# A change to a kernel

A Trainium2 kernel in raw Bass. Each change is traced through the code before it is run; then its result is given, and at the end why.

## The inputs

From the reference program:

~~~python
kernel_name = 'mk_xattn_ffn_d2_seqx_r8_7a8386'
~~~

The reference program's inputs, by name, type and shape:

~~~text
x: float32 [8, 128, 128]
ctx_768: float32 [8, 128, 96]
L0_xattn_Wq: float32 [128, 512]
L0_xattn_Wk: float32 [96, 512]
L0_xattn_Wv: float32 [96, 512]
L0_xattn_Wo: float32 [512, 128]
L0_xattn_bo: float32 [128]
L0_ffn_Wg: float32 [128, 8]
L0_ffn_W1: float32 [8, 128, 256]
L0_ffn_W2: float32 [8, 128, 256]
L0_ffn_W3: float32 [8, 256, 128]
L1_xattn_Wq: float32 [128, 128]
L1_xattn_bq: float32 [128]
L1_xattn_Wk: float32 [96, 128]
L1_xattn_bk: float32 [128]
L1_xattn_Wv: float32 [96, 128]
L1_xattn_bv: float32 [128]
L1_xattn_Wo: float32 [128, 128]
L1_xattn_bo: float32 [128]
L1_ffn_k0: bool [256, 512]
L1_ffn_k1: bool [512, 512]
L1_ffn_k2: bool [512, 128]
L1_ffn_s0: float32 []
L1_ffn_s1: float32 []
L1_ffn_s2: float32 []
~~~

## The kernel

This version passes the check below. Parts that the changes do not touch are left out, as marked.

~~~python
from contextlib import ExitStack
import concourse.bass as bass
from concourse import mybir
F32 = mybir.dt.float32
F32R = mybir.dt.float32r
I32 = mybir.dt.int32
U32 = mybir.dt.uint32
U8 = mybir.dt.uint8
ALU = mybir.AluOpType
ACT = mybir.ActivationFunctionType
X = mybir.AxisListType.X
P = 128
NB = 8
NP = NB // 2
TG = 512
NT = NB * P // TG
C = 128
CK = 96
# ... lines 19 to 22 left out
E = 8
HID = 256
NH = HID // P
H1, D1 = 16, 8
NG = 4
# ... lines 28 to 32 left out
def f32(ap):
    return ap.bitcast(F32)
def program(nc, a, out):
    with ExitStack() as ctx:
# ... lines 37 to 40 left out
        x_sb = sb("x_sb", [P, NB, C])
# ... lines 42 to 44 left out
        zero = sb("zero", [P, 1])
# ... lines 46 to 50 left out
        meanvar = sb("meanvar", [P, NB, 2])
        ve = sb("ve", [P, NB])
        rs = sb("rs", [P, NB])
        nt = sb("nt", [P, NB])
        nu = sb("nu", [P, NB])
        nm = sb("nm", [P, NB])
        xn = sb("xn", [P, NB, C])
# ... lines 58 to 60 left out
        wq0, wk0, w12 = w_raw[:, 0, :], w_raw[0:CK, 1, :], w_raw
# ... lines 62 to 66 left out
        wo0 = sb("wo0", [P, NC0, C])
# ... lines 68 to 94 left out
        comb = sb("comb", [P, E, NB])
        w12_hi = sb("w12_hi", [P, 2, 2 * HID], F32R)
        w12_lo = sb("w12_lo", [P, 2, 2 * HID], F32R)
        w3 = sb("w3", [P, 2, NH, C])
# ... lines 99 to 104 left out
        bo1 = sb("bo1", [P, C])
# ... lines 106 to 115 left out
        k_st = sb("k_st", [P, NG, NB * P], F32R)
        h_a = sb("h_a", [P, 2, NG, TG], F32R)
        ov = sb("ov", [P, NG * P])
        rsum1 = sb("rsum1", [P, H1])
        o1 = sb("o1", [P, C])
        o1T = sb("o1T", [P, C])
        k0_i = sb("k0_i", [P, 2, F1 // 4], I32)
        k1_i = sb("k1_i", [P, F1 // P, F2 // 4], I32)
        k2_i = sb("k2_i", [P, F2 // P, C // 4], I32)
        k0_u, k1_u, k2_u = (k[:, :, :].bitcast(U8) for k in (k0_i, k1_i, k2_i))
        d0_w = sb("d0_w", [P, F1], F32R)
        d1_w = sb("d1_w", [P, F1 // P, F2], F32R)
        d2_w = sb("d2_w", [P, F2 // P, C], F32R)
# ... lines 129 to 134 stand in the diff
        lgT = kT0[0:E, 3, :]
        v1 = v0[:, :, 0:C]
        v_a = qo[:, :, :, :].rearrange("p z a (b h d) -> p (z a b) h d", h=H1, d=VW)
        k1_hi, k1_lo = (h_a[:, 0, 2 * i:2 * i + 2, :].rearrange("p k n -> p (k n)") for i in range(2))
        q_all = h_c[:, :, :, :].rearrange("p s k n -> p (s k n)").rearrange("p (g n) -> p g n", g=NG)
        top_w = probs[:, :, :, :].rearrange("p s h k -> p s (h k)")[:, :, 0:TG].rearrange("p s (g m) -> p s g m", g=NG)
        q_sh = h_a[:, 0, 0:2, :]
# ... lines 142 to 145 left out
        h_at = {(0, 0): h_a, (0, 1): h_b, (1, 0): h_c, (1, 1): h_a}
        yT = oT[:, :, :]
        fin = v_st[:, :, :]
        ps = ctx.enter_context(nc.psum_tensor("ps", [P, 8, 512], F32))
        D_POOL = (0, 2, 8)
        D_BANK = (1, 0, 2, 3, 4, 5)
        ND = len(D_BANK)
        def lo_count(n):
# ... lines 154 to 165 stand in the diff
            return (W_BANK, 0) if b < NB - 1 else (M0, P)
        ld_x, ld_ctx, ld_v0, ld_w0, ld_w1, ld_d = (sem(n) for n in ("ld_x", "ld_ctx", "ld_v0", "ld_w0", "ld_w1", "ld_d"))
        ld_up = [sem("ld_up0"), sem("ld_up1")]
        ld_down = [sem("ld_down0"), sem("ld_down1")]
        stored = sem("stored")
        const_ok, zeros_ok, split_w0, split_w1, masks = (sem(n) for n in (
# ... lines 172 to 175 left out
        ln_st, ln_mv, ln_nw, ln_seed, ln_rs, ln_nm, ln_xn, ln_ps, ln_hi, ln_lo = (sem(n) for n in (
            "ln_st", "ln_mv", "ln_nw", "ln_seed", "ln_rs", "ln_nm", "ln_xn", "ln_ps", "ln_hi", "ln_lo"))
        xb0, xb1 = sem("xb0"), sem("xb1")
        a_q_ps, a_qe, a_qo, a_s, a_max, a_exp, a_pt_ps, a_pt_v, a_pt_a, a_o, a_rs, a_norm, a_oT, a_wo, a_x = (
            sem("a_" + n) for n in ("q_ps", "qe", "qo", "s", "max", "exp", "pt_ps", "pt_v", "pt_a", "o", "rs", "norm",
# ... lines 181 to 183 left out
        b_hi, b_lo, b_h, b_g, b_silu, b_u, b_y, b_acc = (
# ... lines 185 to 193 left out
        A = a
# ... lines 195 to 202 left out
        def _(sp):
            sp.dma_start(ctx_sb[:, :, :], A["ctx_768"].rearrange("b t c -> t b c")).then_inc(ld_ctx, 16)
            sp.dma_start(wv0[:, :], A["L0_xattn_Wv"]).then_inc(ld_v0, 16)
            sp.dma_start(x_sb[:, :, :], A["x"].rearrange("b t c -> t b c")).then_inc(ld_x, 16)
            for dst, src in ((wk0, A["L0_xattn_Wk"]), (wq0, A["L0_xattn_Wq"]),
                             (wo0[:, :, :], A["L0_xattn_Wo"].rearrange("(k p) c -> p k c", p=P)),
                             (bo0[:, :], row(A["L0_xattn_bo"], P)), (wg[:, :], A["L0_ffn_Wg"])):
                sp.dma_start(dst, src).then_inc(ld_w0, 16)
            for dst, src in ((wq1[:, :], A["L1_xattn_Wq"]), (wk1[0:CK, :], A["L1_xattn_Wk"]),
                             (wk1[CK:CK1, :], row(A["L1_xattn_bk"], 1)), (wv1[0:CK, :], A["L1_xattn_Wv"]),
                             (wv1[CK:CK1, :], row(A["L1_xattn_bv"], 1)), (bq1[:, :], row(A["L1_xattn_bq"], 2)),
                             (wo1[:, :], A["L1_xattn_Wo"]), (bo1[:, :], row(A["L1_xattn_bo"], P))):
                sp.dma_start(dst, src).then_inc(ld_w1, 16)
            for dst, src in ((k0_i[:, :, :], A["L1_ffn_k0"].rearrange("(k p) c -> p k c", p=P)),
                             (k1_i[:, :, :], A["L1_ffn_k1"].rearrange("(k p) c -> p k c", p=P)),
                             (k2_i[:, :, :], A["L1_ffn_k2"].rearrange("(k p) c -> p k c", p=P)),
                             (scale[:, 0:1], row(A["L1_ffn_s0"], P)), (scale[:, 1:2], row(A["L1_ffn_s1"], P)),
                             (scale[:, 2:3], row(A["L1_ffn_s2"], P))):
                sp.dma_start(dst, src).then_inc(ld_d, 16)
# ... lines 222 to 239 stand in the diff
            for g in range(NG):
                for p, made in ((0, k1_hi), (1, k1_lo), (2, k1_hi)):
                    sp.dma_start(f32(k_st[p::NS, g, :]), f32(made[32 * g:32 * g + 32, :])).then_inc(k1_st, 16)
            for t in range(NT):
                sp.wait_ge(d_x, t + 1)
                sp.dma_start(out[t * 4:t * 4 + 4].rearrange("b t c -> t b c"),
                             fin[:, t, :].rearrange("p (b c) -> p b c", c=C)).then_inc(stored, 16)
            sp.wait_ge(stored, 16 * NT)
        @block.gpsimd
        def _(pool):
            step = [0]
            def chain(ins):
                step[0] += 1
# ... lines 253 to 259 stand in the diff
                chain(pool.tensor_tensor(h, h, v, ALU.mult))
                chain(pool.tensor_scalar(z, h, -10.0 / 3, None, ALU.add))
                chain(pool.tensor_tensor(z, z, h, ALU.mult))
                chain(pool.tensor_scalar(z, z, 5.0, None, ALU.add))
                chain(pool.tensor_tensor(y, z, y, ALU.mult))
                chain(pool.tensor_tensor(h, y, y, ALU.mult))
                chain(pool.tensor_tensor(h, h, v, ALU.mult))
                chain(pool.tensor_scalar(h, h, -0.5 * 0.375 ** 3, 1.5 * 0.375, ALU.mult, ALU.add))
                pool.tensor_tensor(y, h, y, ALU.mult).then_inc(ln_rs, 1)
            def ln_scale(s, t):
                pool.wait_ge(ln_rs, s)
                for b in range(4 * t, 4 * t + 4):
                    pool.tensor_scalar(xn[:, b, :], x_sb[:, b, :], meanvar[:, b, 0:1], rs[:, b:b + 1],
                                       ALU.subtract, ALU.mult).then_inc(ln_xn, 1)
            pool.memset(f32(ones[:, :]), 1.0).then_inc(const_ok, 1)
            chain(pool.memset(ident[:, :], 0.0))
            chain(pool.memset(zero[:, :], 0.0))
# ... lines 277 to 285 left out
            for w, hi, lo in ((wk0, wk0_hi, wk0_lo), (wq0, wq0_hi, wq0_lo)):
                rows = w.shape[0]
                chain(pool.tensor_copy(hi[0:rows, :], w))
                pool.tensor_tensor(lo[0:rows, :], w, f32(hi[0:rows, :]), ALU.subtract).then_inc(split_w0, 1)
            pool.wait_ge(ld_x, 16)
            for b in range(NB):
                pool.wait_ge(ln_xn, b + 1)
                pool.tensor_tensor(x_sb[:, b, :], x_sb[:, b, :], bo0[:, :], ALU.add).then_inc(xb0, 1)
            pool.wait_ge(ld_w1, 16 * 8)
            def split_repeated(w, hi, lo):
                chain(pool.tensor_copy(stacked(hi), repeated(w)))
                chain(pool.tensor_tensor(stacked(lo), repeated(w), stacked(f32(hi)), ALU.subtract))
                chain(pool.memset(stacked(f32(hi))[:, :, NS - 1, :], 0.0))
                pool.memset(stacked(f32(lo))[:, :, NS - 1, :], 0.0).then_inc(split_w1, 1)
            pool.wait_ge(k0_ps, NC0 * NT)
            chain(pool.tensor_copy(wk1_hi[:, 0:C], wk1[:, :]))
            pool.tensor_tensor(wk1_lo[:, 0:C], wk1[:, :], f32(wk1_hi[:, 0:C]), ALU.subtract).then_inc(split_w1, 1)
# ... lines 303 to 316 stand in the diff
            pool.tensor_scalar(d1_w[:, :, :], k1_u[:, :, :], 2.0, -1.0, ALU.mult, ALU.add).then_inc(d_w, 1)
            pool.tensor_scalar(d2_w[:, :, :], k2_u[:, :, :], 2.0, -1.0, ALU.mult, ALU.add).then_inc(d_w, 1)
            pool.wait_ge(a_q_ps, 2 * NP)
            split_repeated(wq1, wq1_hi, wq1_lo)
            ln_root(1, 0)
            pool.wait_ge(a_wo, NB)
            for buf in range(2):
                split_expert(2 + buf, buf)
# ... lines 325 to 346 stand in the diff
                pool.wait_ge(d_relu_a, n // 2 + 1)
                h = h_at[layer, t]
                pool.tensor_tensor(h[:, 1, m, :], relu[:, n % ND, :], f32(h[:, 0, m, :]), ALU.subtract).then_inc(d_lo_p, 1)
        @block.tensor
        def _(pe):
            def keep_clock(n, bank):
                for _ in range(2 * n):
                    pe.matmul(ps[:, bank, 0:P], ones[:, 0:1].to_broadcast([P, P]), ones[:, :], start=True, stop=True)
            def keep_busy(n, bank):
                for _ in range(n):
                    pe.matmul(ps[:, bank, :], ones[:, :], ones_r[:, :], start=True, stop=True)
            def split3(dst, w_hi, w_lo, x_hi, x_lo, start=True, stop=True):
                pe.matmul(dst, w_hi, x_hi, start=start, stop=False)
                pe.matmul(dst, w_hi, x_lo, start=False, stop=False)
                return pe.matmul(dst, w_lo, x_hi, start=False, stop=stop)
            def ln_transposes(s, t):
                for k in range(4):
                    pe.wait_ge(ln_xn, NB * s + 4 * t + k + 1)
                    ins = pe.transpose(ps[:, LN_BANK[s][t], k * P:(k + 1) * P], xn[:, 4 * t + k, :], ident[:, :])
                ins.then_inc(ln_ps, 1)
# ... lines 367 to 431 left out
            def a_out(p, j, last):
                bank = (M0 if last else 4) + j
# ... lines 434 to 437 left out
                ins.then_inc(a_wo, 1)
            def a_step(p, first, last):
# ... lines 440 to 447 left out
                else:
                    pe.wait_ge(a_x, p * 2)
                    a_probs_turn(p, 0)
                    for t in range(NT):
                        for b in range(4):
                            bs = (4 * t + b) * P
# ... lines 454 to 468 left out
            pe.wait_ge(ctxT_ok, NT)
# ... lines 470 to 473 left out
            pe.wait_ge(ln_lo, NT)
            pe.wait_ge(ln_hi, NT)
            k0_keys(1, 1, 5)
            a_scores(0, 1)
            k0_keys(1, 2, M0)
            k0_keys(1, 3, M0 + 1)
            a_step(0, True, False)
            for p in range(1, NP - 1):
                a_step(p, False, False)
            a_step(NP - 1, False, True)
            def k1_keys(t):
                sl = slice(t * TG, (t + 1) * TG)
                split3(ps[:, M0 + t, :], wk1_hi[:, 0:C], wk1_lo[:, 0:C], ctxT_hi[:, sl], ctxT_lo[:, sl]).then_inc(k1_ps, 1)
            pe.wait_ge(masks, 10)
# ... lines 488 to 494 stand in the diff
                        pe.wait_ge(b_u, v - 1)
# ... lines 496 to 510 stand in the diff
            pe.wait_ge(v1_ok, NT)
            b_hidden(0, 0, 0)
            gate_logits(0)
            ln_transposes(1, 1)
            pe.wait_ge(split_w1, 4)
            k1_keys(0)
            keep_clock(3, 4)
            pe.wait_ge(ln_lo, 2 * NT)
            gate_logits(1)
            k1_keys(1)
            b_hidden(1, 0, 1, (0,))
            pe.wait_ge(g_lT, NT)
            for b in range(NB):
                ins = pe.transpose(ps[:, 5, b * E:(b + 1) * E], lgT[:, b * P:(b + 1) * P], ident[0:E, 0:E])
            ins.then_inc(g_ps, 1)
            b_hidden(1, 0, 1, (1,))
            def b_pair(i, last):
                b_down(i * 4, 0, 0, i)
                pe.wait_ge(b_lo, i * 2 + 2)
                b_hidden(i * 4 + 2, 1, 0)
                b_down(i * 4 + 1, 1, 0, i)
                b_hidden(i * 4 + 3, 1, 1)
                b_down(i * 4 + 2, 0, 1, i)
                pe.wait_ge(b_lo, i * 2 + 3)
# ... lines 535 to 563 stand in the diff
                pe.matmul(ps[:, bank, :], bq1_s[:, gs], ones_r[:, :], start=False, stop=True).then_inc(c_q_ps, 1)
            def c_scores(b, a):
                if a == 0 and b == 4:
                    pe.wait_ge(c_q, NG * NT)
                if b > 0:
                    pe.wait_ge(c_max, 1 if (b, a) == (1, 0) else 2 * b + a)
                for g in range(NG):
                    if b == 0 and a == 0 and g != 1:
                        pe.wait_ge(c_q, max(g + 1, 2))
                    for r in (2 * a, 2 * a + 1):
                        rows, bs = slice(32 * r, 32 * r + 32), slice(b * P, (b + 1) * P)
                        ins = pe.matmul(ps[:, s_bank(b, a) + r % 2, g * P:(g + 1) * P], q_all[rows, g, bs], k_st[rows, g, bs],
# ... lines 576 to 598 left out
            def c_values(b, a):
                pe.wait_ge(c_exp, 2 * b + a + 1)
                if a == 0:
                    if b == 0:
                        pe.wait_ge(c_v, 1)
                    elif b == 1:
                        pe.wait_ge(c_q, NG * NT)
# ... lines 606 to 612 left out
            def c_tail(b, stage):
                bank = t_bank(b)
                if stage == 0:
                    pe.wait_ge(c_ov, b + 1)
                    if b == 0:
                        pe.wait_ge(c_q, NG * NT - 1)
# ... lines 619 to 623 left out
                elif stage == 1:
                    pe.wait_ge(c_norm, b + 1)
                    pe.transpose(ps[:, bank, 0:P], o1[:, :], ident[:, :]).then_inc(c_oT_ps, 1)
                else:
# ... lines 628 to 633 left out
                    pe.matmul(ps[:, ob, oc:oc + C], o1T[:, :], wo1[:, :], start=True, stop=True).then_inc(c_wo, 1)
            def d_unit(n):
# ... lines 636 to 639 left out
                if layer == 0:
                    pe.wait_ge(ln_lo, 3 * NT + t + 1)
                    pe.wait_ge(ln_hi, 3 * NT + t + 1)
# ... lines 643 to 659 left out
            def c_step(s):
# ... lines 661 to 682 left out
                if s == NB - 1:
                    ln_transposes(3, 0)
# ... lines 685 to 692 left out
                if s <= NB:
                    c_tail(s - 1, 0)
                if s == NB - 1:
                    d_unit(0)
                if s >= 2:
# ... lines 698 to 714 stand in the diff
            for s in range(NB + 2):
                c_step(s)
            keep_busy(6, M0 + 1)
            for n in range(4, len(D_ORDER)):
                d_unit(n)
            for t in range(NT):
                pe.wait_ge(d_yT, t + 1)
                for k in range(4):
                    ins = pe.transpose(ps[:, M0 + t, k * P:(k + 1) * P], yT[:, t, k * P:(k + 1) * P], ident[:, :])
                ins.then_inc(d_yT_ps, 1)
        @block.scalar
        def _(act):
            def table(function):
                act.activation(warm[:, :], zero[:, :], function)
            def ln_hi_copy(s, t):
                act.wait_ge(ln_ps, NT * s + t + 1)
                sl = slice(t * TG, (t + 1) * TG)
                act.activation(xT_hi[:, sl], ps[:, LN_BANK[s][t], :], ACT.Copy).then_inc(ln_hi, 1)
# ... lines 733 to 736 left out
            act.wait_ge(ctxT_f, NT)
# ... lines 738 to 748 left out
            def a_query_copy(n):
                act.wait_ge(a_q_ps, n + 2)
                act.activation(q0[:, 2:4, :], ps[:, M0 + 1, :].rearrange("p (k t) -> p k t", k=2), ACT.Copy,
                               scale=D0 ** -0.5).then_inc(a_qo, 1)
            def a_exp_heads(p, j):
                act.wait_ge(a_max, p * 2 + j + 1)
                for h in range(H0):
                    ins = act.activation(probs[:, j, h, :], ps[:, 2 * j + h % 2, (h // 2) * P:(h // 2 + 1) * P], ACT.Exp,
                                         bias=negmax[:, j, h:h + 1], scale=1.0, accum_out=sums[:, j, h:h + 1])
                ins.then_inc(a_exp, 1)
            def a_oT_copy(p, j):
                act.wait_ge(a_o, p * 2 + j + 1)
                act.activation(oT[:, j, :], ps[:, M0 + j, :], ACT.Copy).then_inc(a_oT, 1)
# ... lines 762 to 766 left out
            def a_step(p, last):
# ... lines 768 to 775 left out
                if last:
                    for k in range(NT):
                        act.wait_ge(v1_ps, k + 1)
                        act.activation(v1[:, 4 * k:4 * k + 4, :], ps[:, k, :].rearrange("p (b c) -> p b c", c=C),
                                       ACT.Copy).then_inc(v1_ok, 1)
                    ln_hi_copy(1, 0)
# ... lines 782 to 784 left out
            act.wait_ge(k0_ps, NC0 + 1)
            act.activation(kT0[:, 0, TG:2 * TG], ps[:, 4, :], ACT.Copy).then_inc(k0_ok_a, 1)
            a_exp_heads(0, 0)
            a_exp_heads(0, 1)
            with act.Fori(0, NP - 1) as p:
# ... lines 790 to 797 stand in the diff
                        act.wait_ge(b_u, v - 1)
                    act.activation(silu[:, c, :], ps[:, c, :], ACT.Silu).then_inc(b_silu, 1)
            def k1_high(t):
                act.wait_ge(k1_ps, t + 1)
                act.activation(k1_hi[:, t * TG:(t + 1) * TG], ps[:, M0 + t, :], ACT.Copy).then_inc(k1_h, 1)
            def gate_copy(t):
                act.wait_ge(g_T, t + 1)
                act.activation(lgT[:, t * TG:(t + 1) * TG], ps[0:E, 5 - t, :], ACT.Copy).then_inc(g_lT, 1)
            b_silu_step(0)
            ln_hi_copy(1, 1)
            gate_copy(0)
            gate_copy(1)
            b_silu_step(1)
            for t in range(NT):
                k1_high(t)
# ... lines 813 to 826 stand in the diff
                    act.wait_ge(c_q, n - 1)
                elif n == 0:
# ... lines 829 to 837 stand in the diff
                               scale=D1 ** -0.5).then_inc(c_exp, 1)
            def c_tail(b, stage):
                if stage == 0:
                    act.wait_ge(c_o, 2 * b + 2)
                    act.activation(ov[:, :], ps[:, M0 + b % 2, :], ACT.Copy).then_inc(c_ov, 1)
                else:
                    act.wait_ge(c_oT_ps, b + 1)
                    act.activation(o1T[:, :], ps[:, t_bank(b), 0:P], ACT.Copy).then_inc(c_oT, 1)
            def c_step(s):
                if s < NB:
                    c_exp_half(s, 0)
                if s <= 1:
                    c_query_signed(NG + 2 * s)
                if s == 1:
                    c_query_signed(NG + 3)
# ... lines 853 to 860 left out
                if s == 0:
                    c_query_signed(NG + 1)
                if s >= NB - 1:
                    d_evacuate(s - NB + 1)
            def d_evacuate(n):
# ... lines 866 to 869 left out
                act.activation(h_at[layer, t][:, 0, m, :], ps[:, D_BANK[n % ND], :], ACT.Relu,
                               scale=scale2[:, layer:layer + 1]).then_inc(d_hi, 1)
                if n % 2 == 0:
                    if n >= ND + 4:
                        m = n - ND
# ... lines 875 to 884 stand in the diff
            for n in range(3, 16):
                d_evacuate(n)
                if n == 5:
                    ln_hi_copy(3, 1)
            for t in range(NT):
                act.wait_ge(d_ps, 16 + t + 1)
                act.activation(yT[:, t, :], ps[:, D_BANK[(16 + t) % ND], :], ACT.Copy, scale=scale[:, 2:3]).then_inc(d_yT, 1)
        @block.vector
        def _(dve):
            nwt = [0]
            def ln_stats(b):
                dve.bn_stats(stats[:, b:b + 1, :].rearrange("p o s -> p (o s)") if isinstance(b, int) else
                             stats[:, bass.ds(b, 1), :].rearrange("p o s -> p (o s)"),
                             x_sb[:, b, :] if isinstance(b, int) else
                             x_sb[:, bass.ds(b, 1), :].rearrange("p o c -> p (o c)")).then_inc(ln_st, 1)
# ... lines 900 to 903 left out
            def ln_moments(s, t):
                for b in range(4 * t, 4 * t + 4):
                    dve.wait_ge(ln_st, NB * s + b + 1)
                    dve.bn_aggr(meanvar[:, b, :], stats[:, b, :]).then_inc(ln_mv, 1)
            def ln_guess(s, t):
                bs = slice(4 * t, 4 * t + 4)
# ... lines 910 to 915 left out
            def ln_seed_pool(s, t):
                ln_guess(s, t).then_inc(ln_seed, 1)
            def ln_root(s, t):
                ln_seed_only(s, t)
                ln_refine(t)
            def ln_seed_only(s, t):
                newton(ln_guess(s, t))
            def ln_refine(t):
                bs = slice(4 * t, 4 * t + 4)
# ... lines 925 to 931 left out
            def ln_scale(t):
                for b in range(4 * t, 4 * t + 4):
                    dve.tensor_scalar(xn[:, b, :], x_sb[:, b, :], meanvar[:, b, 0:1], rs[:, b:b + 1],
                                      ALU.subtract, ALU.mult).then_inc(ln_xn, 1)
            def ln_low(s, t):
                dve.wait_ge(ln_hi, NT * s + t + 1)
                sl = slice(t * TG, (t + 1) * TG)
                dve.tensor_tensor(xT_lo[:, sl], ps[:, LN_BANK[s][t], :], f32(xT_hi[:, sl]), ALU.subtract).then_inc(ln_lo, 1)
            def stack_masks():
# ... lines 941 to 949 left out
                dve.tensor_scalar(sign[:, :], is_lo[:, :], -2.0, 1.0, ALU.mult, ALU.add).then_inc(masks, 1)
# ... lines 951 to 956 left out
            for t in range(NT):
                dve.wait_ge(ctxT_h, t + 1)
                sl = slice(t * TG, (t + 1) * TG)
                dve.tensor_tensor(ctxT_lo[:, sl], ctxT[:, sl], f32(ctxT_hi[:, sl]), ALU.subtract).then_inc(ctxT_ok, 1)
            ln_root(0, 1)
            ln_scale(1)
            def k0_copy(t, k, bank):
                dve.wait_ge(k0_ps, NC0 * t + k + 1)
                dve.tensor_copy(kT0[:, k, t * TG:(t + 1) * TG], ps[:, bank, :]).then_inc(k0_ok_v, 1)
# ... lines 966 to 968 left out
            def small_weights():
                dve.wait_ge(ld_d, 16 * 6)
                dve.tensor_tensor(d0_w[:, :], k0_u[:, 0, :], k0_u[:, 1, :], ALU.subtract).then_inc(d_w, 1)
                dve.tensor_scalar(scale2[:, :], scale[:, :], 2.0, None, ALU.mult).then_inc(masks, 1)
                dve.wait_ge(masks, 7)
                dve.tensor_scalar(scale2[:, 0:1], scale2[:, 0:1], 2.0, None, ALU.mult).then_inc(masks, 1)
# ... lines 975 to 977 left out
                dve.tensor_tensor(wg_lo[:, :], wg[:, :], f32(wg_hi[:, :]), ALU.subtract).then_inc(masks, 1)
            def stack_bias():
                dve.wait_ge(masks, 10)
                dve.wait_ge(ld_w1, 16 * 8)
                dve.tensor_scalar(bq1_r[:, :], bq1[:, :], sign[0:2, 2:3], None, ALU.mult).then_inc(masks, 1)
                dve.wait_ge(masks, 11)
                dve.scalar_tensor_tensor(bq1_p[:, :], bq1[:, :], is_lo[0:2, 2:3], f32(bq1_r[:, :]), ALU.mult, ALU.add).then_inc(masks, 1)
# ... lines 985 to 987 left out
            def a_query_copy(n):
                dve.wait_ge(a_q_ps, n + 1)
                dve.tensor_scalar(q0[:, 0:2, :], ps[:, M0, :].rearrange("p (k t) -> p k t", k=2), D0 ** -0.5, None,
                                  ALU.mult).then_inc(a_qe, 1)
# ... lines 992 to 999 left out
            def a_normalise(p, j):
# ... lines 1001 to 1003 left out
                dve.tensor_tensor(probs[:, j, :, :], probs[:, j, :, :],
                                  rsum[:, j, :].unsqueeze(2).to_broadcast([P, H0, P]), ALU.mult).then_inc(a_norm, 1)
            def a_residual(p, j, last):
                dve.wait_ge(a_wo, p * 2 + j + 1)
                xs = x_sb[:, bass.ds(p * 2 + j, 1), :].rearrange("p o c -> p (o c)")
                dve.tensor_tensor(xs, ps[:, (M0 if last else 4) + j, 0:C], xs, ALU.add).then_inc(a_x, 1)
            def a_step(p, first, last):
# ... lines 1011 to 1022 left out
                if last:
                    a_probsT_copy(p)
                    dve.wait_ge(ln_rs, 1)
# ... lines 1026 to 1053 left out
            def b_gate(q, slot):
                for c in range(NH):
                    v = q * NH + c
                    dve.wait_ge(b_silu, v + 1)
                    dve.wait_ge(b_g, v + 1)
                    dve.tensor_tensor(uT[:, slot, c, :], ps[:, 2 + c, :], silu[:, c, :], ALU.mult).then_inc(b_u, 1)
            def b_add(q, slot, e, t, before):
                dve.wait_ge(b_y, q + 1)
                dve.wait_ge(b_acc, before)
                for k in range(4):
                    b = 4 * t + k
                    ins = dve.scalar_tensor_tensor(x_sb[:, b, :], ps[:, 4 + slot, k * C:(k + 1) * C],
                                                   comb[:, bass.ds(e, 1), b:b + 1].rearrange("p o b -> p (o b)"),
                                                   x_sb[:, b, :], ALU.mult, ALU.add)
                ins.then_inc(b_acc, 1)
            def k1_low(t):
                dve.wait_ge(k1_h, t + 1)
                sl = slice(t * TG, (t + 1) * TG)
                dve.tensor_tensor(k1_lo[:, sl], ps[:, M0 + t, :], f32(k1_hi[:, sl]), ALU.subtract).then_inc(k1_l, 1)
# ... lines 1073 to 1075 left out
            dve.tensor_copy(lg[:, :, :].rearrange("p b e -> p (b e)"), ps[:, 5, 0:NB * E]).then_inc(g_lg, 1)
# ... lines 1077 to 1083 left out
            dve.tensor_tensor(gd[:, :], top[:, :, 1], top[:, :, 0], ALU.subtract).then_inc(g_d, 1)
            dve.wait_ge(g_idx, NB)
            dve.tensor_copy(topf[:, :, :], topi[:, :, :]).then_inc(g_f, 1)
            b_gate(1, 1)
            dve.wait_ge(g_w, 1)
            dve.tensor_scalar(gw[:, 0, :], gw[:, 1, :], -1.0, 1.0, ALU.mult, ALU.add).then_inc(g_w, 1)
            dve.wait_ge(g_f, 1)
            dve.wait_ge(g_w, 2)
            for k in range(2):
                dve.tensor_tensor(pick[:, k, :, :], iota_e[:, :, :], topf[:, :, k:k + 1].to_broadcast([P, NB, E]),
                                  ALU.is_equal).then_inc(g_pick, 1)
            for k in range(2):
                dve.wait_ge(g_pick, k + 1)
                dve.tensor_tensor(picked[:, k, :, :], pick[:, k, :, :], gw[:, k, :].unsqueeze(2).to_broadcast([P, NB, E]),
                                  ALU.mult).then_inc(g_sel, 1)
            dve.wait_ge(g_sel, 2)
            for t in range(NT):
                bs = slice(4 * t, 4 * t + 4)
                dve.tensor_tensor(comb[:, :, bs].rearrange("p e b -> p b e"), picked[:, 0, bs, :], picked[:, 1, bs, :],
# ... lines 1103 to 1109 stand in the diff
                b_add(q + 1, 1, e, 1, q + 2)
                b_gate(q + 3, 1)
                b_add(q + 2, 0, e + 1, 0, q + 3)
# ... lines 1113 to 1140 stand in the diff
                dve.tensor_reduce(top, ps[:, s_bank(b, a):s_bank(b, a) + 2, :].rearrange("p r (g k) -> p r g k", g=NG), X, ALU.max,
                                  negate=True).then_inc(c_max, 1)
            def c_shift(b):
                dve.wait_ge(c_w, b + 1)
                dve.tensor_tensor(q_sh[:, b % 2, :].rearrange("p (g q) -> p g q", g=NG),
                                  ps[:, W_BANK, :].rearrange("p (g q) -> p g q", g=NG),
                                  f32(q_all[:, :, b * P:(b + 1) * P]), ALU.add).then_inc(c_qa, 1)
            def c_normalise(b):
# ... lines 1149 to 1155 left out
                dve.tensor_tensor(o1[:, :].rearrange("p (g r d) -> p r g d", r=4, d=D1), o[:, :, :, 0:D1],
                                  rsum.unsqueeze(3).to_broadcast([P, 4, NG, D1]), ALU.mult).then_inc(c_norm, 1)
            def c_residual(b):
                dve.wait_ge(c_wo, b + 1)
                ob, oc = o_cols(b)
                dve.tensor_tensor(x_sb[:, b, :], ps[:, ob, oc:oc + C], x_sb[:, b, :], ALU.add).then_inc(c_x, 1)
                dve.wait_ge(c_x, b + 1)
                ln_stats(b)
            def c_step(s):
# ... lines 1165 to 1188 left out
                if s == 2:
                    dve.wait_ge(xb1, NB)
# ... lines 1191 to 1195 left out
            def d_whole(n):
# ... lines 1197 to 1199 left out
                layer = D_ORDER[n][0]
                dve.tensor_scalar(relu[:, n % ND, :], ps[:, D_BANK[n % ND], :], scale2[:, layer:layer + 1], 0.0,
                                  ALU.mult, ALU.max).then_inc(d_relu_v, 1)
            def d_low(n):
                layer, t, m = D_ORDER[n]
                h = h_at[layer, t]
# ... lines 1206 to 1213 stand in the diff
            c_top(1, 0)
            c_shift(0)
            ln_low(2, 1)
            c_top(1, 1)
            for s in range(NB + 2):
# ... lines 1219 to 1221 left out
            ln_root(3, 1)
            ln_scale(1)
# ... lines 1224 to 1230 left out
            for t in range(NT):
                dve.wait_ge(d_yT_ps, t + 1)
                dve.tensor_tensor(fin[:, t, :], ps[:, M0 + t, :],
                                  x_sb[:, 4 * t:4 * t + 4, :].rearrange("p b c -> p (b c)"), ALU.add).then_inc(d_x, 1)
# ... lines 1235 to 1257 left out
~~~

## The check

Each version is built for the chip and then run in the instruction-level simulator with its race detector on. The run must end, and the outputs must be finite and agree with the reference within bounds. A version can fail by a data race, a semaphore race, a deadlock, NaN or inf, wrong values, a read of memory that it has not written, or a refusal by the build. The simulator fills memory that was never written with NaN and refuses most reads of bytes that still belong to an earlier tile. The race detector takes semaphore waits and drains, with what follows from them, as order. Queue order serves between TensorE's matmuls and transposes, except in the row-tile case below; on another engine it does not order a compute instruction's write after an earlier compute instruction's read, whatever the distance. It also counts as data races, when nothing orders them, two engines on one PSUM bank and 32-partition quadrant, reads included; two matmuls from different row tiles of one tiling mode into one bank and quadrant; and two Pool instructions in which different Q7 cores both read or both write the same 16 partitions, the cores being counted from each operand's start partition. A wait on an engine's compute instruction covers its earlier compute instructions. Most reads of SBUF or PSUM bytes last written under another tensor's name are refused, padding included.

## Change 1, to the kernel above

~~~diff
--- before.py
+++ after.py
@@ -129,6 +129,9 @@
         scale = sb("scale", [P, 3])
         scale2 = sb("scale2", [P, 3])
         h_c = sb("h_c", [P, 2, F1 // P, TG], F32R)
+        W_HI = (w12_hi[:, 0, :], w12_hi[:, 1, :], h_a[:, 1, 0, :], h_a[:, 1, 1, :])
+        W_LO = (w12_lo[:, 0, :], w12_lo[:, 1, :], h_a[:, 1, 2, :], h_a[:, 1, 3, :])
+        W_DOWN = (w3[:, 0], w3[:, 1], wo0[:, 0:NH, :], wo0[:, NH:2 * NH, :])
         uT = kT0[:, 0:2, :].rearrange("p t (c n) -> p t c n", c=NH)
         silu = kT0[:, 2, :].rearrange("p (c n) -> p c n", c=NH)
         relu = kT0[:, :, :].rearrange("p t (c n) -> p (t c) n", c=2)
@@ -154,12 +157,15 @@
             return sum((m in D_POOL) == (n in D_POOL) for m in range(n + 1))
         M0 = 6
         NK1 = 16 * NG * 3
-        LN_BANK = ((M0, 5), (4, M0 + 1), (3, M0 + 1), (0, M0 + 1))
+        LATE = [(e, t) for t in range(NT) for e in range(E - 4, E)]
+        LAST_BANK = (5, 4, 2, 3)
+        SEEDED = {(1, 0): 1, (2, 0): 2, (2, 1): 3}
+        LN_BANK = ((M0, 5), (4, M0 + 1), (M0, M0 + 1), (0, M0 + 1))
         S_BANK, E_BANK, W_BANK = 0, 2, 4
         def s_bank(b, a):
             return E_BANK if (b, a) == (0, 1) else S_BANK
         def q_bank(n):
-            return n if n < NG else 5 + 2 * (n % 2)
+            return M0 + n % 2 if n < NG else 5 + 2 * (n % 2)
         def t_bank(b):
             return 5 if b < NB - 1 else M0
         def o_cols(b):
@@ -222,18 +228,24 @@
             def load_up(e, buf):
                 sp.dma_start(w12[:, buf, 0:HID], A["L0_ffn_W1"][bass.ds(e, 1)].rearrange("o p h -> p (o h)")).then_inc(ld_up[buf], 16)
                 sp.dma_start(w12[:, buf, HID:2 * HID], A["L0_ffn_W2"][bass.ds(e, 1)].rearrange("o p h -> p (o h)")).then_inc(ld_up[buf], 16)
-            def load_down(e, buf):
-                sp.dma_start(w3[:, buf, :, :], A["L0_ffn_W3"][bass.ds(e, 1)].rearrange("o (k p) c -> p (o k) c", p=P)).then_inc(ld_down[buf], 16)
+            def load_down(e, slot):
+                sp.dma_start(W_DOWN[slot], A["L0_ffn_W3"][bass.ds(e, 1)].rearrange("o (k p) c -> p (o k) c", p=P)).then_inc(ld_down[slot % 2], 16)
             sp.wait_ge(split_w0, 2)
             for buf in range(2):
                 load_up(buf, buf)
                 load_down(buf, buf)
-            with sp.Fori(1, E // 2) as i:
+            with sp.Fori(1, E // 2 - 1) as i:
                 for buf in range(2):
                     sp.wait_ge(b_lo, i * 2 + (buf - 1))
                     load_up(i * 2 + buf, buf)
                     sp.wait_ge(b_y, i * 4 + (2 * buf - 2))
                     load_down(i * 2 + buf, buf)
+            sp.wait_ge(a_wo, NB)
+            for buf in range(2):
+                e = E - 2 + buf
+                sp.wait_ge(b_lo, e - 1)
+                load_up(e, buf)
+                load_down(e, 2 + buf)
             sp.wait_ge(k1_fill, 1)
             sp.wait_ge(k1_h, NT)
             sp.wait_ge(k1_l, NT)
@@ -253,7 +265,7 @@
                 ins.then_inc(pool_step, 1)
                 pool.wait_ge(pool_step, step[0])
             def ln_root(s, t):
-                pool.wait_ge(ln_seed, s)
+                pool.wait_ge(ln_seed, SEEDED[s, t])
                 bs = slice(4 * t, 4 * t + 4)
                 v, y, h, z = ve[:, bs], rs[:, bs], nt[:, bs], nu[:, bs]
                 chain(pool.tensor_tensor(h, y, y, ALU.mult))
@@ -303,14 +315,15 @@
             pool.wait_ge(split_w1, 1)
             pool.memset(f32(ones_r[:, :]), 1.0).then_inc(split_w1, 1)
             pool.memset(f32(bq1_s[:, :]), 0.0).then_inc(split_w1, 1)
-            def split_expert(e, buf):
+            def split_expert(e, slot):
+                buf = slot % 2
                 pool.wait_ge(ld_up[buf], (e - buf) * 16 + 32)
-                if not isinstance(e, int) or e >= 2:
+                if e >= 2 and slot < 2:
                     pool.wait_ge(b_g, e * 4 - 4)
-                pool.tensor_tensor(w12_hi[:, buf, :], w12[:, buf, :], zero[:, :].to_broadcast([P, 2 * HID]),
+                pool.tensor_tensor(W_HI[slot], w12[:, buf, :], zero[:, :].to_broadcast([P, 2 * HID]),
                                    ALU.add).then_inc(b_hi, 1)
                 pool.wait_ge(b_hi, e + 1)
-                pool.tensor_tensor(w12_lo[:, buf, :], w12[:, buf, :], f32(w12_hi[:, buf, :]), ALU.subtract).then_inc(b_lo, 1)
+                pool.tensor_tensor(W_LO[slot], w12[:, buf, :], f32(W_HI[slot]), ALU.subtract).then_inc(b_lo, 1)
             split_expert(0, 0)
             split_expert(1, 1)
             pool.wait_ge(ld_d, 16 * 6)
@@ -325,22 +338,22 @@
             pool.wait_ge(masks, 6)
             pool.tensor_copy(k_st[:, :, :].rearrange("p g n -> p (g n)"),
                              is_lo[:, 1:2].to_broadcast([P, NG * NB * P])).then_inc(k1_fill, 1)
-            with pool.Fori(2, E // 2) as i:
-                for buf in range(2):
-                    split_expert(i * 2 + buf, buf)
+            for slot in range(4):
+                split_expert(E - 4 + slot, slot)
             pool.memset(top_w, 0.0).then_inc(zeros_ok, 1)
             chain(pool.memset(qo[:, :, :, :], 0.0))
             chain(pool.memset(v_a[:, :, :, D1:D1 + 1], 1.0))
             pool.wait_ge(v1_ok, NT)
             pool.tensor_copy(v_a[:, :, :, 0:D1], v1.rearrange("p b (h d) -> p b h d", d=D1)).then_inc(c_v, 1)
-            for b in range(NB):
-                if b == 4:
-                    ln_root(2, 1)
-                    pool.wait_ge(ln_rs, 2)
-                    chain(pool.tensor_tensor(nm[:, 4:NB], meanvar[:, 4:NB, 0], rs[:, 4:NB], ALU.mult))
-                    pool.tensor_scalar(nm[:, 4:NB], nm[:, 4:NB], -1.0, None, ALU.mult).then_inc(ln_nm, 1)
-                pool.wait_ge(ln_xn, 2 * NB + b + 1)
-                pool.tensor_tensor(x_sb[:, b, :], x_sb[:, b, :], bo1[:, :], ALU.add).then_inc(xb1, 1)
+            for t in range(NT):
+                bs = slice(4 * t, 4 * t + 4)
+                ln_root(2, t)
+                pool.wait_ge(ln_rs, SEEDED[2, t])
+                chain(pool.tensor_tensor(nm[:, bs], meanvar[:, bs, 0], rs[:, bs], ALU.mult))
+                pool.tensor_scalar(nm[:, bs], nm[:, bs], -1.0, None, ALU.mult).then_inc(ln_nm, 1)
+                for b in range(4 * t, 4 * t + 4):
+                    pool.wait_ge(ln_xn, 2 * NB + b + 1)
+                    pool.tensor_tensor(x_sb[:, b, :], x_sb[:, b, :], bo1[:, :], ALU.add).then_inc(xb1, 1)
             for n in D_POOL:
                 layer, t, m = D_ORDER[n]
                 pool.wait_ge(d_hi, n + 1)
@@ -488,7 +501,7 @@
             def gate_logits(t):
                 split3(ps[0:E, 5 - t, :], wg_hi[:, :], wg_lo[:, :],
                        xT_hi[:, t * TG:(t + 1) * TG], xT_lo[:, t * TG:(t + 1) * TG]).then_inc(g_T, 1)
-            def b_hidden(q, buf, t, chunks=range(NH)):
+            def b_hidden(q, slot, t, chunks=range(NH)):
                 for c in chunks:
                     v = q * NH + c
                     if not (isinstance(q, int) and q == 0):
@@ -496,15 +509,20 @@
                     sl = slice(t * TG, (t + 1) * TG)
                     for half, bank, s in ((0, c, b_h), (HID, 2 + c, b_g)):
                         w = slice(half + c * P, half + (c + 1) * P)
-                        split3(ps[:, bank, :], w12_hi[:, buf, w], w12_lo[:, buf, w],
+                        split3(ps[:, bank, :], W_HI[slot][:, w], W_LO[slot][:, w],
                                xT_hi[:, sl], xT_lo[:, sl]).then_inc(s, 1)
-            def b_down(q, slot, buf, i):
-                pe.wait_ge(ld_down[buf], i * 16 + 16)
+            def b_down(q, slot, weights, i, each=False):
+                pe.wait_ge(ld_down[weights % 2], i * 16 + 16)
                 pe.wait_ge(b_u, q * NH + NH)
                 for k in range(4):
+                    if each and k == 1:
+                        pe.wait_ge(b_acc, 2 * E + 1)
                     for c in range(NH):
-                        ins = pe.matmul(ps[:, 4 + slot, k * C:(k + 1) * C], uT[:, slot, c, k * P:(k + 1) * P],
-                                        w3[:, buf, c, :], start=(c == 0), stop=(c == NH - 1))
+                        bank = LAST_BANK[k] if each else 4 + slot
+                        ins = pe.matmul(ps[:, bank, k * C:(k + 1) * C], uT[:, slot, c, k * P:(k + 1) * P],
+                                        W_DOWN[weights][:, c, :], start=(c == 0), stop=(c == NH - 1))
+                    if each and k < 3:
+                        ins.then_inc(b_y, 1)
                 ins.then_inc(b_y, 1)
             pe.wait_ge(ln_lo, 2 + 1)
             pe.wait_ge(b_lo, 1)
@@ -535,29 +553,25 @@
                 b_hidden(i * 4 + 4, 0, 0)
                 b_down(i * 4 + 3, 1, 1, i)
                 if last:
-                    pe.wait_ge(b_lo, E)
+                    pe.wait_ge(b_lo, i * 2 + 4)
                     b_hidden(i * 4 + 5, 1, 0)
                 else:
                     b_hidden(i * 4 + 5, 0, 1)
-            with pe.Fori(0, NP - 2) as i:
-                b_pair(i, False)
-            b_pair(NP - 2, True)
-            q = 2 * E - 4
-            b_down(q, 0, 0, NP - 1)
-            b_hidden(q + 2, 0, 1)
-            b_down(q + 1, 1, 1, NP - 1)
-            b_hidden(q + 3, 1, 1)
-            b_down(q + 2, 0, 0, NP - 1)
-            b_down(q + 3, 1, 1, NP - 1)
-            keep_busy(3, M0 + 1)
-            ln_transposes(2, 0)
-            keep_busy(7, M0)
+            b_pair(0, False)
+            b_pair(1, True)
+            def b_late_down(n):
+                e, t = LATE[n]
+                b_down(E + n, n % 2, e - (E - 4), e // 2, n == E - 1)
+            def b_late_hidden(n):
+                e, t = LATE[n]
+                pe.wait_ge(b_lo, e + 1)
+                b_hidden(E + n, e - (E - 4), t)
             def c_queries(n):
                 g, t = n % NG, n // NG
                 bank = q_bank(n)
                 pe.wait_ge(ln_lo, 2 * NT + t + 1)
                 pe.wait_ge(ln_hi, 2 * NT + t + 1)
-                if n >= NG + 2:
+                if n >= 2:
                     pe.wait_ge(c_q, n - 1)
                 gs, sl = slice(g * P, (g + 1) * P), slice(t * TG, (t + 1) * TG)
                 split3(ps[:, bank, :], wq1_hi[:, gs], wq1_lo[:, gs], xT_hi[:, sl], xT_lo[:, sl], stop=False)
@@ -698,17 +712,27 @@
                     c_tail(s - 2, 2)
                 if s >= NB:
                     d_unit(s - NB + 2)
+            for n in range(5):
+                b_late_down(n)
+                b_late_hidden(n + 2)
+            b_late_down(5)
+            ln_transposes(2, 0)
+            b_late_hidden(7)
             pe.wait_ge(masks, 13)
-            for n in range(NG):
-                c_queries(n)
+            c_queries(0)
+            c_queries(1)
+            b_late_down(6)
+            c_queries(2)
+            c_queries(3)
+            b_late_down(7)
             pe.wait_ge(k1_st, NK1)
-            keep_busy(6, M0)
             c_scores(0, 0)
+            pe.wait_ge(b_acc, 2 * E + 5)
             c_scores(0, 1)
-            keep_busy(5, M0)
+            keep_busy(7, M0)
             c_scores(1, 0)
+            keep_busy(4, M0)
             ln_transposes(2, 1)
-            keep_busy(2, M0)
             c_turn_max(0)
             keep_busy(2, M0)
             c_scores(1, 1)
@@ -790,8 +814,8 @@
                 a_step(p, False)
             a_step(NP - 1, True)
             table(ACT.Silu)
-            def b_silu_step(q):
-                for c in range(NH):
+            def b_silu_step(q, chunks=range(NH)):
+                for c in chunks:
                     v = q * NH + c
                     act.wait_ge(b_h, v + 1)
                     if not (isinstance(q, int) and q == 0):
@@ -813,14 +837,23 @@
             act.wait_ge(g_d, 1)
             act.activation(gw[:, 1, :], gd[:, :], ACT.Sigmoid).then_inc(g_w, 1)
             table(ACT.Silu)
-            with act.Fori(0, NP - 1) as i:
+            with act.Fori(0, NP - 2) as i:
                 b_silu_step(i * 4 + 2)
                 b_silu_step(i * 4 + 3)
                 b_silu_step(i * 4 + 4)
                 b_silu_step(i * 4 + 5)
-            b_silu_step(2 * E - 2)
+            for q in range(E + 2, 2 * E - 2):
+                b_silu_step(q)
+            def ln_scale(s, t):
+                act.wait_ge(ln_nm, NT * (s - 2) + t + 1)
+                for b in range(4 * t, 4 * t + 4):
+                    act.activation(xn[:, b, :], x_sb[:, b, :], ACT.Identity, bias=nm[:, b:b + 1],
+                                   scale=rs[:, b:b + 1]).then_inc(ln_xn, 1)
+            b_silu_step(2 * E - 2, (0,))
+            ln_scale(2, 0)
+            b_silu_step(2 * E - 2, (1,))
+            ln_hi_copy(2, 0)
             b_silu_step(2 * E - 1)
-            table(ACT.Exp)
             def c_query_signed(n):
                 act.wait_ge(c_q_ps, n + 1)
                 if n >= 2:
@@ -829,9 +862,11 @@
                     act.wait_ge(masks, 10)
                 act.activation(part[:, n % 2, :], ps[:, q_bank(n), :], ACT.Copy,
                                scale=sign[:, 0:1]).then_inc(c_part, 1)
-            ln_hi_copy(2, 0)
-            for n in range(NG):
-                c_query_signed(n)
+            c_query_signed(0)
+            c_query_signed(1)
+            table(ACT.Exp)
+            c_query_signed(2)
+            c_query_signed(3)
             def c_exp_half(b, a):
                 act.wait_ge(c_st, 2 * b + a + 1)
                 act.activation(p1T[:, a, :, :, :].rearrange("p r g q -> p r (g q)"), ps[:, E_BANK:E_BANK + 2, :], ACT.Exp,
@@ -875,10 +910,7 @@
                         act.wait_ge(d_lo_p if m in D_POOL else d_lo, lo_count(m))
                     act.activation(relu[:, n % ND, :], ps[:, D_BANK[n % ND], :], ACT.Relu,
                                    scale=scale2[:, layer:layer + 1]).then_inc(d_relu_a, 1)
-            act.wait_ge(ln_nm, 1)
-            for b in range(4, NB):
-                act.activation(xn[:, b, :], x_sb[:, b, :], ACT.Identity, bias=nm[:, b:b + 1],
-                               scale=rs[:, b:b + 1]).then_inc(ln_xn, 1)
+            ln_scale(2, 1)
             ln_hi_copy(2, 1)
             for s in range(NB + 2):
                 c_step(s)
@@ -1103,7 +1135,7 @@
                                   ALU.add).then_inc(b_acc, 1)
             for t in range(NT):
                 k1_low(t)
-            with dve.Fori(0, NP - 1) as i:
+            with dve.Fori(0, NP - 2) as i:
                 q, e = i * 4, i * 2
                 b_add(q, 0, e, 0, q + 1)
                 b_gate(q + 2, 0)
@@ -1113,28 +1145,40 @@
                 b_gate(q + 4, 0)
                 b_add(q + 3, 1, e + 1, 1, q + 4)
                 b_gate(q + 5, 1)
-            q = 2 * E - 4
-            b_add(q, 0, E - 2, 0, q + 1)
-            b_gate(q + 2, 0)
-            b_add(q + 1, 1, E - 1, 0, q + 3)
-            dve.wait_ge(b_acc, q + 4)
+            def b_late_add(n):
+                e, t = LATE[n]
+                b_add(E + n, n % 2, e, t, E + n + 2 if n % 4 else E + n + 1)
+            b_late_add(0)
+            b_gate(E + 2, 0)
+            b_late_add(1)
+            b_gate(E + 3, 1)
+            b_late_add(2)
+            b_gate(E + 4, 0)
+            b_late_add(3)
+            dve.wait_ge(b_acc, E + 6)
             for b in range(4):
                 ln_stats(b)
-            b_gate(q + 3, 1)
-            ln_root(2, 0)
-            ln_scale(0)
-            b_add(q + 2, 0, E - 2, 1, q + 3)
+            b_gate(E + 5, 1)
+            ln_seed_pool(2, 0)
+            b_late_add(4)
+            b_gate(E + 6, 0)
+            b_late_add(5)
             ln_low(2, 0)
-            b_add(q + 3, 1, E - 1, 1, q + 5)
-            dve.wait_ge(b_acc, q + 6)
-            for b in range(4, NB):
-                ln_stats(b)
+            b_gate(E + 7, 1)
             def c_query_stack(n):
                 g, t = n % NG, n // NG
                 dve.wait_ge(c_part, n + 1)
                 dve.scalar_tensor_tensor(q_all[:, g, t * TG:(t + 1) * TG], ps[:, q_bank(n), :],
                                          is_lo[:, 0:1], f32(part[:, n % 2, :]), ALU.mult, ALU.add).then_inc(c_q, 1)
-            ln_seed_pool(2, 1)
+            def b_last_add(k):
+                dve.wait_ge(b_y, 2 * E + k)
+                dve.wait_ge(b_acc, 2 * E + 1)
+                b = 4 + k
+                dve.scalar_tensor_tensor(x_sb[:, b, :], ps[:, LAST_BANK[k], k * C:(k + 1) * C], comb[:, E - 1, b:b + 1],
+                                         x_sb[:, b, :], ALU.mult, ALU.add).then_inc(b_acc, 1)
+            def b_last_stats(k):
+                dve.wait_ge(b_acc, 2 * E + 2 + k)
+                ln_stats(4 + k)
             def c_top(b, a):
                 dve.wait_ge(c_s, 2 * b + a + 1)
                 top = top_w[:, b % 2, :, :].rearrange("p g (r m) -> p r g m", r=4)[:, 2 * a:2 * a + 2, :, NS - 1]
@@ -1206,8 +1250,17 @@
                 dve.wait_ge(d_hi, n + 1)
                 dve.wait_ge(d_relu_a if n % 2 == 0 else d_relu_v, n // 2 + 1)
                 dve.tensor_tensor(h[:, 1, m, :], relu[:, n % ND, :], f32(h[:, 0, m, :]), ALU.subtract).then_inc(d_lo, 1)
-            for n in range(NG):
-                c_query_stack(n)
+            c_query_stack(0)
+            c_query_stack(1)
+            b_late_add(6)
+            c_query_stack(2)
+            c_query_stack(3)
+            b_last_add(0)
+            for k in range(1, 4):
+                b_last_add(k)
+                b_last_stats(k - 1)
+            b_last_stats(3)
+            ln_seed_pool(2, 1)
             dve.wait_ge(zeros_ok, 1)
             c_top(0, 0)
             c_top(0, 1)
~~~

### Trace

1. The diff, in order.
- W_HI, W_LO and W_DOWN add expert slots 2 and 3 in `h_a[:, 1, 0..3]` and `wo0`.
- LN_BANK[2] becomes (6, 7), `q_bank(n<4)` alternates 6 and 7, and LAST_BANK and SEEDED are new.
- SP: `load_down` takes a slot and counts on `ld_down[slot % 2]`. The loop covers experts 2 to 5; experts 6 and 7 load after it.
- Pool: `split_expert` by slot, and `ln_root(2, 0)` and `(2, 1)` with `nm`.
- PE: two `b_pair` calls, then a late order (experts 4 to 7 on t=0, then t=1). The last down is split over banks 5, 4, 2, 3.
- ACT: silu order, `ln_scale(2, t)`, table order.
- DVE: late adds, last adds and stats.

2. Shapes. `h_a` is [P,2,4,512], and `h_a[:, 1, 0, :]` holds 512 columns = 2*HID. `k1_hi`, `k1_lo` and `q_sh` all lie in `h_a[:, 0]`, so they are disjoint from the new slots. `wo0[:, 0:NH, :]` is [P,2,128], the shape of `w3[:, 0]`. The old wo0 readers end by `sp.wait_ge(a_wo, NB)`, which stands before the new loads. Expert and slot agree: 4→0, 5→1, 6→2, 7→3.

3. Are the up weights safe? `load_up(6, 0)` waits b_lo >= 5, which is expert 4's split done, and that split read w12[:, 0]. `load_up(7, 1)` waits b_lo >= 6. Slots 0 and 1 are rewritten for experts 4 and 5 only after b_g >= 12 and 16, which are units 0 to 5 and 0 to 7. Expert 2 is units 4 and 5, expert 3 is 6 and 7, so that closes. `ld_up[0]` for expert 6 comes after b_lo 5, and expert 4's split waited for its full 96 on it, so the counts on `ld_up` stay ordered.

4. b_acc. Two comb increments come first, so the add of unit q leaves q+3. Late unit 8 waits 9 (unit 6's add); units 9, 10, 11 wait 11, 12, 13, each the previous add on the same rows. Then `b_acc >= E + 6 = 14` is unit 11, before the stats of blocks 0 to 3. Unit 14 waits 16, and 17 follows it. `b_last_add(k)` waits b_y 16+k: unit 14 leaves b_y 15, and the four pieces give 16 to 19. The counts agree.

5. Could the split last down collide in PSUM? k=0 goes to bank 5, whose last reader is `b_late_add(5)`; DVE issues that before `b_gate(E + 7)`, and PE waits b_u 32, which covers it. k=1 goes to bank 4 after b_acc >= 17, which is `b_late_add(6)`, the reader of bank 4. Banks 2 and 3 were read by `b_gate(15)`, inside b_u 32. `c_scores(0, 1)` into banks 2 and 3 waits b_acc 21, all four last adds. These close.

6. Banks 6 and 7. `ln_transposes(2, 0)` uses bank 6 after the k1 reads, which precede the late gates on DVE and so the b_u waits. `c_queries(0)` reuses it after ln_lo 5 and ln_hi 5. `c_queries(2)` waits c_q 1, and (3) waits 2. `keep_busy(7, M0)` follows the c_q 4 wait in `c_scores(0, 0)`.

7. Can the new order lock? PE reaches hidden of unit 14, down 13, then the transposes. They need ACT's `ln_scale(2, 0)`, which needs ln_nm 1 from Pool, seeded by DVE before late add 4. Pool needs ld_up of experts 6 and 7, whose SP waits are b_y 8 and b_lo 6, both met earlier. For the last down, PE waits b_acc 17, and DVE's late add 6 needs b_y 15 from `b_late_down(6)`, already issued. No cycle. The xT_hi overwrite for t=0 follows ln_ps 5, after unit 11's hidden matmuls in PE order.

8. Now `ld_down`. Who increments it, and what orders those increments? The third load on `ld_down[0]` is expert 4, issued in trip i=2 after `sp.wait_ge(b_y, 6)`. The fourth is `load_down(6, 2)`, on the same semaphore through `ld_down[slot % 2]`. In between, SP waits b_lo 4, b_y 8, a_wo 8 and b_lo 5.

9. Does any of these imply that expert 4's down load has landed? b_y 8 is unit 7's down; units 4 to 7 wait only `ld_down >= 32`. b_lo 5 is Pool's split of expert 4, which waits `ld_up[0]` and b_g 12, neither of them ld_down. The first wait for expert 4's load is `b_late_down(0)`, that is `pe.wait_ge(ld_down[0], 2 * 16 + 16)` = 48, and it comes after b_y 8 on PE; nothing on SP waits for unit 8's down.

10. So the loads of experts 4 and 6 can both be in flight on `ld_down[0]`, starting from 32, and by SP's waits alone the wait for 48 can be met by increments of either. The Trainium skill's DMA page says a DMA's 16 increments come from engines finishing independently, and that two in-flight DMAs sharing one semaphore let an earlier threshold pass before the earlier data landed. Both loads being issued from SP does not order their completions, by the same page. Formerly `load_down(6, 0)` waited b_y 10, unit 9's down, which is behind the 48 wait; the shortened loop removed that wait.

11. `ld_down[1]` repeats it: expert 5's load after b_y 8, expert 7's after b_lo 6 (split of expert 5, waiting ld_up and b_g 16). By SP's waits alone, the wait of 48 for unit 9 has two candidate loads.

12. Remaining: ln_seed counts 1, 2, 3 match SEEDED; ln_nm 1 and 2 match the ACT waits; `uT` slots are rewritten only after the add that waited that slot's b_y. On usual timing the early load lands first, so values would probably be right. If the wait is ambiguous, it is so on every schedule as far as ordering goes, and the semaphore race precedes any wrong data. The forecast is a refusal for a wait on `ld_down` that two unordered loads can meet, with some chance that the detector sees the early load as landed.

Verdict before the run: it fails with a semaphore race (chance of passing: 27 in 100).

### Result

The version passed the check. It also gave the right result on a Trainium2 chip.

## Why change 1 passed

A near version failed with a data race:

~~~text
PsumBankConflict: PSUM bank conflict (core 0): DVE READ(ps) and the earlier PE WRITE(ps) both use PSUM bank 5, partitions 0-31, and nothing orders them: the earlier instruction is PE instruction #718 and engine DVE is only synchronized with PE instructions through #712.
Prior Instruction I-1252 :  PE Matmult out=[dt.float32@ps_set+2944:[[4096, 128], [1, 128]]] in=[dt.float32@wo0_set+384:[[512, 128], [1, 128]], dt.float32@kT0_set+1920:[[4096, 128], [1, 128]]] start_tensor_calc=False stop_tensor_calc=True tile_size=(128, 128) tile_position=(0, 0)  update:S[b_y]++1
[cut]
~~~

From that version to this one:

~~~diff
--- before.py
+++ after.py
@@ -159,4 +159,5 @@
         NK1 = 16 * NG * 3
         LATE = [(e, t) for t in range(NT) for e in range(E - 4, E)]
+        LAST_BANK = (5, 4, 2, 3)
         SEEDED = {(1, 0): 1, (2, 0): 2, (2, 1): 3}
         LN_BANK = ((M0, 5), (4, M0 + 1), (M0, M0 + 1), (0, M0 + 1))
@@ -515,6 +516,9 @@
                 pe.wait_ge(b_u, q * NH + NH)
                 for k in range(4):
+                    if each and k == 1:
+                        pe.wait_ge(b_acc, 2 * E + 1)
                     for c in range(NH):
-                        ins = pe.matmul(ps[:, 4 + slot, k * C:(k + 1) * C], uT[:, slot, c, k * P:(k + 1) * P],
+                        bank = LAST_BANK[k] if each else 4 + slot
+                        ins = pe.matmul(ps[:, bank, k * C:(k + 1) * C], uT[:, slot, c, k * P:(k + 1) * P],
                                         W_DOWN[weights][:, c, :], start=(c == 0), stop=(c == NH - 1))
                     if each and k < 3:
@@ -724,4 +728,5 @@
             pe.wait_ge(k1_st, NK1)
             c_scores(0, 0)
+            pe.wait_ge(b_acc, 2 * E + 5)
             c_scores(0, 1)
             keep_busy(7, M0)
@@ -1170,5 +1175,5 @@
                 dve.wait_ge(b_acc, 2 * E + 1)
                 b = 4 + k
-                dve.scalar_tensor_tensor(x_sb[:, b, :], ps[:, 5, k * C:(k + 1) * C], comb[:, E - 1, b:b + 1],
+                dve.scalar_tensor_tensor(x_sb[:, b, :], ps[:, LAST_BANK[k], k * C:(k + 1) * C], comb[:, E - 1, b:b + 1],
                                          x_sb[:, b, :], ALU.mult, ALU.add).then_inc(b_acc, 1)
             def b_last_stats(k):
~~~

The tightest place is the last down, whose four pieces DVE adds one by one while PE still writes the later ones. `LAST_BANK = (5, 4, 2, 3)` gives each piece its own bank, and `pe.wait_ge(b_acc, 2 * E + 1)` holds pieces 1 to 3 until `b_late_add(6)` has read bank 4 (unit 14 leaves b_acc 17). Banks 2 and 3 are free through b_u 32, and `c_scores(0, 1)` takes them only after b_acc 21.

In the near version all pieces stayed in bank 5 (`ps[:, 5, k * C:(k + 1) * C]`). Offset 2944 is 5*512 + 384, so I-1252 is piece k=3, c=1, and wo0+384 and kT0+1920 agree. At two matmuls a piece, #712 ends piece 0 and #718 ends piece 3. The DVE read is therefore `b_last_add(0)`, ordered by b_y 16 only through piece 0. The deciding rule, in the check and the Trainium skill's PSUM page, is that two engines may not share a bank and quadrant unordered, even at disjoint columns.

The shared `ld_down` counts remain, and none of SP's waits orders expert 4's down load before expert 6's; but PE's wait for 48 stands behind b_lo 6, so behind expert 5's up loads, which SP issued after expert 4's down load. The check did not report it.

The trace in hindsight. Step 12 and the verdict drew the wrong forecast from steps 10 and 11. It was assumed, without support, that nothing on PE or Pool puts the wait for 48 behind expert 4's down load. No printed line shows how the check treats two loads from one SP queue on one semaphore; the result shows it raised nothing here.

Early data loss also needs the later load's increments to arrive before the earlier load has landed. Between the loads of experts 4 and 6, SP waits b_y 8 (unit 7's down) and b_lo 5 (Pool's split of expert 4, which may already be done); that margin was not measured. The passing version still has this sharing, for experts 4 and 6 and for 5 and 7.

Step 5 visited the deciding place and its counts hold (17, 21, 32), but it did not state that the separate banks are what allow DVE to read piece 0 during pieces 1 to 3.

To carry over. When a matmul result is handed over piece by piece, check that pieces still being written lie in other PSUM banks or 32-partition quadrants than the piece being read, and that each bank's previous reader is waited for. A DMA semaphore shared by two loads in flight is not by itself a certain failure of the check: look first for what puts the wait behind the earlier load, on the waiting engine too.
